# A change to a kernel

A Trainium2 kernel in Tile for eight cores. Each change is traced through the code before it is run; then its result is given, and at the end why.

## The inputs

From the reference program:

~~~python
kernel_name = 'mk_prb_d1_jaxref_r8_7519e2'
~~~

The reference program's inputs, by name, type and shape, before any split over the cores:

~~~text
L0_attn_x: bfloat16 [4, 1024, 128]
L0_attn_rby: bfloat16 [3]
L0_attn_Wq: bfloat16 [128, 128]
L0_attn_bq: bfloat16 [128]
L0_attn_Wk: bfloat16 [128, 128]
L0_attn_bk: bfloat16 [128]
L0_attn_Wv: bfloat16 [128, 128]
L0_attn_bv: bfloat16 [128]
L0_attn_Wo: bfloat16 [128, 128]
L0_attn_bo: bfloat16 [128]
L0_attn_ln_gamma: bfloat16 [128]
L0_attn_ln_beta: bfloat16 [128]
L0_ffn_gate_w: bfloat16 [128, 8]
L0_ffn_gate_b: bfloat16 [8]
L0_ffn_w1: bfloat16 [8, 128, 512]
L0_ffn_b1: bfloat16 [8, 512]
L0_ffn_w2: bfloat16 [8, 512, 128]
L0_ffn_b2: bfloat16 [8, 128]
~~~

## The kernel

This version passes the check below. Lines that stand in the diff are not repeated here, as marked.

~~~python
import math
from contextlib import ExitStack
import ml_dtypes
import numpy as np
import concourse.bass as bass
from concourse import mybir
from concourse.kernels.custom_comms.mesh import tile_mesh_allgather_device
F32 = mybir.dt.float32
BF16 = mybir.dt.bfloat16
I32 = mybir.dt.int32
U32 = mybir.dt.uint32
# ... lines 12 to 24 stand in the diff
    nc = tc.nc
    out = outs[0]
    v, s, g, pe_, sy = nc.vector, nc.scalar, nc.gpsimd, nc.tensor, nc.sync
    x = ins["L0_attn_x"]
    with ExitStack() as ctx:
        P1 = ctx.enter_context(tc.sbuf_pool(name="p1", bufs=1))
        WK = ctx.enter_context(tc.sbuf_pool(name="wk", bufs=2))
        PT = ctx.enter_context(tc.sbuf_pool(name="pt", bufs=4))
        HT = ctx.enter_context(tc.sbuf_pool(name="ht", bufs=3))
        SL = ctx.enter_context(tc.sbuf_pool(name="slow", bufs=1))
        psS = ctx.enter_context(tc.psum_pool(name="psS", bufs=2))
        psA = ctx.enter_context(tc.psum_pool(name="psA", bufs=1))
        psF = ctx.enter_context(tc.psum_pool(name="psF", bufs=3))
        def sb(shape, dt, name):
# ... lines 39 to 206 stand in the diff
            v.tensor_scalar(kb[:], kb[:], 1.0 / 1024.0, None, op0=ALU.mult)
            dk = sb([128, 1024], BF16, "dk")
            v.tensor_scalar(dk[:], KT[:], kb[:], None, op0=ALU.subtract)
            v.tensor_tensor(dk[:], dk[:], dk[:], op=ALU.mult)
            qq = sb([128, 512], BF16, "qq")
            v.tensor_tensor(qq[:], QT[:], QT[:], op=ALU.mult)
            qk = sb([128, 512], BF16, "qk")
            v.tensor_scalar(qk[:], QT[:], kb[:], None, op0=ALU.mult)
            mx = sb([128, 4], F32, "mx")
            yield
            for i, src in enumerate([dk[:, 0:512], dk[:, 512:1024], qq[:], qk[:]]):
                f = fbank()
                pe_.matmul(f[:], bd, src, start=True, stop=True)
                v.tensor_reduce(out=mx[:, i:i + 1], in_=f[:], op=ALU.max, axis=AX.X, apply_absolute_value=(i == 3))
                yield
            v.tensor_tensor(mx[:, 0:1], mx[:, 0:1], mx[:, 1:2], op=ALU.max)
            v.tensor_tensor(mx[:, 0:1], mx[:, 0:1], mx[:, 2:3], op=ALU.mult)
            v.tensor_scalar(mx[:, 0:1], mx[:, 0:1], SPREAD_LIMIT * SPREAD_LIMIT, None, op0=ALU.is_le)
            v.tensor_scalar(mx[:, 3:4], mx[:, 3:4], MEAN_LIMIT, None, op0=ALU.is_le)
            fl = sb([128, 1], BF16, "fl")
            v.tensor_tensor(fl[:], mx[:, 0:1], mx[:, 3:4], op=ALU.mult)
            f = fbank()
# ... lines 229 to 244 stand in the diff
                pe_.matmul(f[:, j * 8:j * 8 + 8], xnTo[:, j * 128:(j + 1) * 128], gw[:], start=True, stop=True)
            v.tensor_tensor(lg[:], f[:, 0:32].rearrange("p (j e) -> p j e", e=8),
                            gbias[:].unsqueeze(1).to_broadcast([128, 4, 8]), op=ALU.add)
            for j in range(4):
                m8 = WK.tile([128, 8], F32, name="m8")
                i8 = WK.tile([128, 8], U32, name="i8")
                f8 = WK.tile([128, 2], F32, name="f8")
                mk = WK.tile([128, 8], F32, name="mk")
                v.max(m8[:], lg[:, j])
                v.max_index(i8[:], m8[:], lg[:, j])
                v.tensor_copy(f8[:], i8[:, 0:2])
                v.tensor_scalar(mk[:], io8[:], f8[:, 0:1], None, op0=ALU.is_equal)
                v.scalar_tensor_tensor(mask[:, j], io8[:], f8[:, 1:2], mk[:], op0=ALU.is_equal, op1=ALU.max)
            v.tensor_copy(mpad[:, :, 0:8], mask[:])
            yield
            f = fbank((128, 4, 128), BF16)
            for j in range(4):
                pe_.transpose(f[:, j], mpad[:, j], idb)
            v.tensor_copy(maskT[:].rearrange("p (j q) -> p j q", j=4), f[:])
            f = fbank()
            for j in range(4):
                pe_.matmul(f[:, j * 128:(j + 1) * 128], maskT[:, j * 128:(j + 1) * 128], b2[:], start=True, stop=True)
            v.tensor_tensor(acc[:], acc[:], f[:].rearrange("p (j d) -> p j d", j=4), op=ALU.add)
            yield
            b1f = sb([128, 8, 4], F32, "b1f")
            v.tensor_copy(b1f[:], b1[:])
            for e in range(8):
                h1 = HT.tile([128, 4, 512], BF16, name="h1")
                for c in range(4):
                    f = fbank()
                    pe_.matmul(f[:], w1[:, e].rearrange("p (q c) -> p q c", c=4)[:, :, c], xnTo[:], start=True, stop=True)
                    v.tensor_scalar(h1[:, c], f[:], b1f[:, e, c:c + 1], 0.0, op0=ALU.add, op1=ALU.max)
                    yield
                f = fbank()
                for j in range(4):
                    for c in range(4):
                        pe_.matmul(f[:, j * 128:(j + 1) * 128], h1[:, c, j * 128:(j + 1) * 128], w2[:, e, c],
                                   start=(c == 0), stop=(c == 3))
                    if j < 3:
                        yield
                for j in range(4):
# ... lines 286 to 336 stand in the diff
        rs2 = sb([128, 4], F32, "rs2")
        OT = sb([128, 4, 128], BF16, "OT")
        def project(ci):
            j0, nj = CHUNKS[ci]
            last = ci == len(CHUNKS) - 1
            ot = fbank((128, 4, 128), BF16)
            yp = fbank((128, 4, 128))
            for j in range(nj):
                pe_.matmul(yp[:, j], hbT[:, (j0 + j) * 128:(j0 + j + 1) * 128], idb, start=True, stop=False)
                pe_.transpose(ot[:, j], O[:, j0 + j], idb)
                v.tensor_scalar(OT[:, j0 + j], ot[:, j], cols[:, 2:3], sc[:, 3:4], op0=ALU.add, op1=ALU.mult)
                pe_.matmul(yp[:, j], OT[:, j0 + j], wT[:, 3], start=False, stop=True)
                st2 = WK.tile([128, 6], F32, name="st2")
                v.bn_stats(st2[:], yp[:, j])
                v.bn_aggr(mv2[:, j0 + j], st2[:])
            js = slice(j0, j0 + nj)
            if last:
                s.activation(rs2[:, js], mv2[:, js, 1], ACT.Sqrt, bias=sc[:, 4:5])
            for j in range(nj):
                v.scalar_tensor_tensor(U[:, j0 + j], yp[:, j], mv2[:, j0 + j, 0:1], gam[:], op0=ALU.subtract, op1=ALU.mult)
# ... lines 357 to 363 stand in the diff
            every = sb([128, 8, nj, 128], BF16, "every%d" % ci)
            for j in range(nj):
                v.scalar_tensor_tensor(mine[:, j], U[:, j0 + j], rs2[:, j0 + j:j0 + j + 1], acc[:, j0 + j],
                                       op0=ALU.mult, op1=ALU.add)
            tile_mesh_allgather_device(tc, every[:].rearrange("p r j d -> p r (j d)"), mine[:].rearrange("p j d -> p (j d)"),
                                       "R p f -> S p R f", replica_groups=[list(range(8))])
            sy.dma_start(out=ov[:, 0:4, j0:j0 + nj], in_=every[:, 0:4])
# ... lines 371 to 385 stand in the diff
                    v.tensor_scalar(m[:], m[:], -1.0, None, op0=ALU.mult)
                    for c in range(2):
                        s.activation(pr[:, c * 512:(c + 1) * 512], sps[c][:], ACT.Exp, bias=m[:])
                    prT = SL.tile([128, 8, 128], BF16, name="prT")
                    for c in range(2):
                        tp = fbank((128, 4, 128), BF16)
                        for k in range(4):
                            pe_.transpose(tp[:, k], pr[:, (4 * c + k) * 128:(4 * c + k + 1) * 128], idb)
# ... lines 394 to 403 stand in the diff
                pe_.transpose(tp[:, j], Os[:, j], idb)
            v.tensor_scalar(OsT[:], tp[:], sc[:, 3:4], None, op0=ALU.mult)
# ... lines 406 to 454 stand in the diff
~~~

## The check

Each version is built for the chip and then run in the instruction-level simulator with its race detector on. The run must end, and the outputs must be finite and agree with the reference within bounds. A version can fail by a data race, a semaphore race, a deadlock, NaN or inf, wrong values, a read of memory that it has not written, or a refusal by the build. The simulator fills memory that was never written with NaN and refuses most reads of bytes that still belong to an earlier tile. Tile gives a tile its slot at its first write; tiles of one tag take their slots in the order in which the code first writes them, while other ready work may be reordered; a deadlock over slots is found when the kernel is built. The race detector takes semaphore waits and drains, with what follows from them, as order. Queue order serves between TensorE's matmuls and transposes, except in the row-tile case below; on another engine it does not order a compute instruction's write after an earlier compute instruction's read, whatever the distance. It also counts as data races, when nothing orders them, two engines on one PSUM bank and 32-partition quadrant, reads included; two matmuls from different row tiles of one tiling mode into one bank and quadrant; and two Pool instructions in which different Q7 cores both read or both write the same 16 partitions, the cores being counted from each operand's start partition. A wait on an engine's compute instruction covers its earlier compute instructions. Most reads of SBUF or PSUM bytes last written under another tensor's name are refused, padding included.

## Change 1, to the kernel above

~~~diff
--- before.py
+++ after.py
@@ -12,13 +12,14 @@
 ALU = mybir.AluOpType
 ACT = mybir.ActivationFunctionType
 AX = mybir.AxisListType
+EG = mybir.EngineType
 SHIFT = 35.0
 MEAN_LIMIT = 30.0
 SPREAD_LIMIT = 85.0
 EPS = 1e-5
 MAGIC = 0x5F3759DF
 CHUNKS = [(0, 3), (3, 1)]
-GUARD_AT = 12
+GUARD_AT = 16
 def input_shard_spec():
     return {"L0_attn_x": (("core_a", "core_b"), None, None)}
 def kernel(tc, ins, outs):
@@ -39,168 +40,243 @@
             return P1.tile(shape, dt, name=name)
         def fbank(shape=(128, 512), dt=F32):
             return psF.tile(list(shape), dt, name="f", tag="f")
+        p_idx = np.arange(128)
+        cst = np.zeros((128, 10), dtype=np.float32)
+        cst[:, 0] = 10000.0 ** (-2.0 * (2 * (p_idx // 2)) / 128.0) / (2.0 * math.pi)
+        cst[:, 1] = 768.0 + 0.25 * (p_idx % 2)
+        for i in range(8):
+            cst[:, 2 + i] = ((p_idx // 8) % 8 == i)
+        mats = np.concatenate([np.eye(128), (p_idx[:, None] // 8 == p_idx[None, :] // 8)], axis=1).astype(ml_dtypes.bfloat16)
+        cst_d, mats_d = nc.inline_tensor(cst, name="cst"), nc.inline_tensor(mats, name="mats")
+        own = nc.partition_id() % 2
+        oth = 1 - own
         xt = sb([128, 2, 4, 128], BF16, "xt")
-        xv = x[0].rearrange("(h p j) d -> p h j d", h=2, p=128, j=4)
-        sy.dma_start(out=xt[:, 0], in_=xv[:, 0])
-        s.dma_start(out=xt[:, 1], in_=xv[:, 1])
+        xtf = xt[:].rearrange("p h j d -> p (h j d)")
         rby = sb([128, 3], BF16, "rby")
-        g.dma_start(out=rby[:], in_=ins["L0_attn_rby"][None, :].to_broadcast([128, 3]))
-        p_idx = np.arange(128)
-        cst = np.zeros((128, 18), dtype=np.float32)
-        cst[:, 0] = 10000.0 ** (-2.0 * (2 * (p_idx // 2)) / 128.0) / (2.0 * math.pi)
-        cst[:, 1] = 0.25 * (p_idx % 2)
-        for i in range(16):
-            cst[:, 2 + i] = (p_idx // 8 == i)
-        ct = sb([128, 18], F32, "ct")
-        sy.dma_start(out=ct[:], in_=nc.inline_tensor(cst, name="cst")[:, :])
-        mats = np.concatenate([np.eye(128), (p_idx[:, None] // 8 == p_idx[None, :] // 8)], axis=1).astype(ml_dtypes.bfloat16)
+        ct = sb([128, 10], F32, "ct")
         cm = sb([128, 2, 128], BF16, "cm")
-        sy.dma_start(out=cm[:].rearrange("p a b -> p (a b)"), in_=nc.inline_tensor(mats, name="mats")[:, :])
-        idb, bd = cm[:, 0], cm[:, 1]
         wall = sb([128, 4, 128], BF16, "wall")
-        for i, n in enumerate(["Wk", "Wq", "Wv", "Wo"]):
-            sy.dma_start(out=wall[:, i], in_=ins["L0_attn_" + n][:, :])
-        pos = sb([128, 1024], F32, "pos")
-        g.iota(pos[:].rearrange("p (h j q) -> p h j q", h=2, j=4), pattern=[[512, 2], [1, 4], [4, 128]], base=0,
-               channel_multiplier=0, allow_small_or_imprecise_dtypes=True)
-        rows = sb([128, 128], BF16, "rows")
-        g.memset(rows[:], 0.0)
-        for i, n in enumerate(["bq", "bk", "bv", "bo"]):
-            g.dma_start(out=rows[i:i + 1, :], in_=ins["L0_attn_" + n][None, :])
-        V = sb([128, 8, 16, 9], BF16, "V")
-        g.memset(V[:, :, :, 8:9], 1.0)
-        ones = sb([128, 128], BF16, "ones")
-        g.memset(ones[:], 1.0)
-        io8 = sb([128, 8], F32, "io8")
-        g.iota(io8[:], pattern=[[1, 8]], base=0, channel_multiplier=0, allow_small_or_imprecise_dtypes=True)
-        mpad = sb([128, 4, 128], BF16, "mpad")
-        g.memset(mpad[:], 0.0)
-        b2 = sb([128, 128], BF16, "b2")
-        g.memset(b2[:], 0.0)
+        colb = sb([128, 4], BF16, "colb")
         w1 = sb([128, 8, 512], BF16, "w1")
         w2 = sb([128, 8, 4, 128], BF16, "w2")
-        for q in range(4):
-            sy.dma_start(out=w1[:, 2 * q:2 * q + 2], in_=ins["L0_ffn_w1"][2 * q:2 * q + 2].rearrange("e h f -> h e f"))
-            sy.dma_start(out=w2[:, 2 * q:2 * q + 2], in_=ins["L0_ffn_w2"][2 * q:2 * q + 2].rearrange("e (p c) h -> p e c h", c=4))
         b1 = sb([128, 8, 4], BF16, "b1")
-        with nc.allow_non_contiguous_dma(reason="small bias"):
-            g.dma_start(out=b1[:], in_=ins["L0_ffn_b1"].rearrange("e (p c) -> p e c", c=4))
         gw = sb([128, 8], BF16, "gw")
-        g.dma_start(out=gw[:], in_=ins["L0_ffn_gate_w"][:, :])
         gbias = sb([128, 8], BF16, "gbias")
-        g.dma_start(out=gbias[:], in_=ins["L0_ffn_gate_b"][None, :].to_broadcast([128, 8]))
         gb = sb([128, 2, 128], BF16, "gb")
-        g.dma_start(out=gb[:, 0], in_=ins["L0_attn_ln_gamma"][None, :].to_broadcast([128, 128]))
-        g.dma_start(out=gb[:, 1], in_=ins["L0_attn_ln_beta"][None, :].to_broadcast([128, 128]))
-        g.dma_start(out=b2[0:8, :], in_=ins["L0_ffn_b2"][:, :])
-        own = nc.partition_id() % 2
+        b2 = sb([128, 128], BF16, "b2")
+        pos = sb([128, 512], F32, "pos")
+        V = sb([128, 8, 16, 9], BF16, "V")
+        ones = sb([128, 128], BF16, "ones")
+        io8 = sb([128, 8], F32, "io8")
+        mpad = sb([128, 4, 128], BF16, "mpad")
         sc = sb([128, 8], F32, "sc")
         warm = sb([128, 2], F32, "warm")
-        v.memset(warm[:], 0.0)
-        s.activation(warm[:, 0:1], warm[:, 1:2], ACT.Sin)
-        pm = 0.1 * math.sin(2.0 * math.pi * 0.25)
-        v.tensor_scalar(sc[:, 0:1], rby[:, 2:3], pm, 1.0, op0=ALU.mult, op1=ALU.add)
-        v.reciprocal(sc[:, 0:1], sc[:, 0:1])
-        v.tensor_tensor(sc[:, 0:1], sc[:, 0:1], ct[:, 0:1], op=ALU.mult)
-        u = sb([128, 1024], F32, "u")
-        kk = sb([128, 1024], F32, "kk")
+        u = sb([128, 2, 512], F32, "u")
+        ph = sb([128, 2, 512], I32, "ph")
+        offs = sb([128, 2], F32, "offs")
         peT = sb([128, 1024], BF16, "peT")
-        big = 1.5 * 2.0 ** 23
-        for h in range(2):
-            sl = slice(h * 512, h * 512 + 512)
-            s.activation(u[:, sl], pos[:, sl], ACT.Identity, scale=sc[:, 0:1], bias=ct[:, 1:2])
-            v.tensor_scalar(kk[:, sl], u[:, sl], big, big, op0=ALU.add, op1=ALU.subtract)
-            g.tensor_tensor(u[:, sl], u[:, sl], kk[:, sl], op=ALU.subtract)
-            s.activation(peT[:, sl], u[:, sl], ACT.Sin, scale=6.283185)
-        s.activation(warm[:, 0:1], warm[:, 1:2], ACT.Exp)
-        def rsqrt(dst, var, eps, n, tag):
-            a = WK.tile([128, n], F32, name=tag + "a", tag=tag + "a")
-            na = WK.tile([128, n], F32, name=tag + "n", tag=tag + "n")
-            y = WK.tile([128, n], F32, name=tag + "y", tag=tag + "y")
-            t = WK.tile([128, n], F32, name=tag + "t", tag=tag + "t")
-            v.tensor_scalar(a[:], var, eps, None, op0=ALU.add)
-            v.tensor_scalar(na[:], var, eps, -0.5, op0=ALU.add, op1=ALU.mult)
-            v.tensor_scalar(t[:].bitcast(I32), a[:].bitcast(I32), 1, None, op0=ALU.logical_shift_right)
-            v.tensor_scalar(y[:].bitcast(I32), t[:].bitcast(I32), -1.0, float(MAGIC), op0=ALU.mult, op1=ALU.add)
-            for it in range(2):
-                v.tensor_tensor(t[:], y[:], y[:], op=ALU.mult)
-                v.tensor_tensor(t[:], t[:], na[:], op=ALU.mult)
-                v.scalar_tensor_tensor(dst if it == 1 else y[:], t[:], 1.5, y[:], op0=ALU.add, op1=ALU.mult)
         xn = sb([128, 2, 4, 128], BF16, "xn")
         rstd = sb([128, 8], F32, "rstd")
         nmr = sb([128, 8], F32, "nmr")
         mv = sb([128, 8, 2], F32, "mv")
-        for h in range(2):
-            hs = slice(h * 4, h * 4 + 4)
-            for j in range(4):
-                st = WK.tile([128, 6], F32, name="st%d" % (h * 4 + j))
-                v.bn_stats(st[:], xt[:, h, j])
-                v.bn_aggr(mv[:, h * 4 + j], st[:])
-            rsqrt(rstd[:, hs], mv[:, hs, 1], EPS, 4, "r1%d" % h)
-            v.scalar_tensor_tensor(nmr[:, hs], mv[:, hs, 0], -1.0, rstd[:, hs], op0=ALU.mult, op1=ALU.mult)
-            for j in range(4):
-                i = h * 4 + j
-                if j == 3:
-                    s.activation(xn[:, h, j], xt[:, h, j], ACT.Identity, scale=rstd[:, i:i + 1], bias=nmr[:, i:i + 1])
-                else:
-                    v.tensor_scalar(xn[:, h, j], xt[:, h, j], mv[:, i, 0:1], rstd[:, i:i + 1], op0=ALU.subtract, op1=ALU.mult)
-        v.tensor_scalar(sc[:, 1:2], rby[:, 0:1], 0.1, 1.0, op0=ALU.mult, op1=ALU.add)
-        v.scalar_tensor_tensor(sc[:, 1:2], rby[:, 1:2], 0.05, sc[:, 1:2], op0=ALU.mult, op1=ALU.add)
-        v.scalar_tensor_tensor(sc[:, 1:2], rby[:, 2:3], 0.15, sc[:, 1:2], op0=ALU.mult, op1=ALU.add)
-        tension = abs(1.0 - 1.0)
-        assert tension == 0.0
-        v.tensor_scalar(sc[:, 1:2], sc[:, 1:2], 1.0 / math.sqrt(8.0), None, op0=ALU.mult)
-        hm = ct[:, 2:18]
         wT = sb([128, 4, 128], BF16, "wT")
         cols = sb([128, 4], F32, "cols")
         sbq = sb([128, 1], F32, "sbq")
         sm0 = sb([128, 1], F32, "sm0")
-        xnT = sb([128, 1024], BF16, "xnT")
         hT = sb([128, 1024], BF16, "hT")
         KT = sb([128, 1024], BF16, "KT")
         QT = sb([128, 512], BF16, "QT")
-        QM = sb([128, 16, 512], BF16, "QM")
+        QP = sb([128, 8, 512], BF16, "QP")
         xnTo = sb([128, 512], BF16, "xnTo")
         hbT = sb([128, 512], BF16, "hbT")
-        xo = sb([128, 4, 128], BF16, "xo")
         acc = sb([128, 4, 128], F32, "acc")
         mask = sb([128, 4, 8], F32, "mask")
         maskT = sb([128, 512], BF16, "maskT")
         flagi = sb([128, 1], I32, "flagi")
         O = sb([128, 4, 128], BF16, "O")
         gam = sb([128, 128], F32, "gam")
-        wps = fbank((128, 4, 128), BF16)
-        for i in range(4):
-            pe_.transpose(wps[:, i], wall[:, i], idb)
-        s.copy(wT[:], wps[:])
-        rps = fbank((128, 128), BF16)
-        pe_.transpose(rps[:], rows[:], idb)
-        v.tensor_copy(cols[:], rps[:, 0:4])
-        v.tensor_tensor(sbq[:], cols[:, 0:1], sc[:, 1:2], op=ALU.mult)
-        v.tensor_tensor(sm0[:], hm[:, 0:1], sc[:, 1:2], op=ALU.mult)
-        kp = psS.tile([128, 2, 512], F32, name="sg")
-        for h in range(2):
-            tp = fbank((128, 4, 128), BF16)
-            for j in range(4):
-                pe_.transpose(tp[:, j], xn[:, h, j], idb)
-            sl = slice(h * 512, h * 512 + 512)
-            v.tensor_tensor(hT[:, sl], tp[:].rearrange("p j q -> p (j q)"), peT[:, sl], op=ALU.add)
-            s.copy(xnT[:, sl], tp[:].rearrange("p j q -> p (j q)"))
-            pe_.matmul(kp[:, h], wT[:, 0], hT[:, sl], start=True, stop=True)
-            s.activation(KT[:, sl], kp[:, h], ACT.Identity, bias=cols[:, 1:2])
-        qp = psS.tile([128, 2, 512], F32, name="sg")
-        pe_.matmul(qp[:, 0], wT[:, 1], hT[:, bass.ds(own * 512, 512)], start=True, stop=True)
-        v.tensor_scalar(QM[:, 0], qp[:, 0], cols[:, 0:1], sm0[:], op0=ALU.add, op1=ALU.mult)
-        s.activation(QT[:], qp[:, 0], ACT.Identity, scale=sc[:, 1:2], bias=sbq[:])
-        for i in range(1, 16):
-            g.tensor_scalar(QM[:, i], QT[:], hm[:, i:i + 1], 1.0, op0=ALU.mult, op1=ALU.mult)
-        for h in range(2):
-            vp = fbank((128, 4, 128))
-            for j in range(4):
-                k = h * 4 + j
-                pe_.matmul(vp[:, j], hT[:, k * 128:(k + 1) * 128], wT[:, 2], start=True, stop=True)
-            v.tensor_copy(V[:, h * 4:h * 4 + 4, :, 0:8], vp[:].rearrange("p j (h d) -> p j h d", d=8))
-        v.tensor_copy(xnTo[:], xnT[:, bass.ds(own * 512, 512)])
+        idb, bd = cm[:, 0], cm[:, 1]
+        hm = ct[:, 2:10]
+        def rsqrt_ops(dst, var, eps, n, tag):
+            a = WK.tile([128, n], F32, name=tag + "a", tag=tag + "a")
+            na = WK.tile([128, n], F32, name=tag + "n", tag=tag + "n")
+            y = WK.tile([128, n], F32, name=tag + "y", tag=tag + "y")
+            t = WK.tile([128, n], F32, name=tag + "t", tag=tag + "t")
+            ops = [
+                lambda: v.tensor_scalar(a[:], var, eps, None, op0=ALU.add),
+                lambda: v.tensor_scalar(na[:], var, eps, -0.5, op0=ALU.add, op1=ALU.mult),
+                lambda: v.tensor_scalar(t[:].bitcast(I32), a[:].bitcast(I32), 1, None, op0=ALU.logical_shift_right),
+                lambda: v.tensor_scalar(y[:].bitcast(I32), t[:].bitcast(I32), -1.0, float(MAGIC), op0=ALU.mult, op1=ALU.add),
+            ]
+            for it in range(2):
+                ops += [
+                    lambda: v.tensor_tensor(t[:], y[:], y[:], op=ALU.mult),
+                    lambda: v.tensor_tensor(t[:], t[:], na[:], op=ALU.mult),
+                    lambda d=(dst if it == 1 else y[:]): v.scalar_tensor_tensor(d, t[:], 1.5, y[:], op0=ALU.add, op1=ALU.mult),
+                ]
+            return ops
+        with tc.manual_schedule(engines={EG.PE, EG.Activation, EG.DVE, EG.Pool}):
+            xv = x[0].rearrange("(h p j) d -> p h j d", h=2, p=128, j=4)
+            with nc.allow_non_contiguous_dma(reason="small bias"):
+                sy.dma_start(out=xt[:, 0], in_=xv[:, 0])
+                s.dma_start(out=xt[:, 1], in_=xv[:, 1])
+                sy.dma_start(out=rby[:], in_=ins["L0_attn_rby"][None, :].to_broadcast([128, 3]))
+                s.dma_start(out=ct[:], in_=cst_d[:, :])
+                sy.dma_start(out=cm[:].rearrange("p a b -> p (a b)"), in_=mats_d[:, :])
+                for i, n in ((1, "q"), (0, "k")):
+                    sy.dma_start(out=wall[:, i], in_=ins["L0_attn_W" + n][:, :])
+                    sy.dma_start(out=colb[:, 1 - i:2 - i], in_=ins["L0_attn_b" + n][:].unsqueeze(1))
+                for i, n in ((2, "v"), (3, "o")):
+                    sy.dma_start(out=wall[:, i], in_=ins["L0_attn_W" + n][:, :])
+                    sy.dma_start(out=colb[:, i:i + 1], in_=ins["L0_attn_b" + n][:].unsqueeze(1))
+                for q in range(4):
+                    sy.dma_start(out=w1[:, 2 * q:2 * q + 2], in_=ins["L0_ffn_w1"][2 * q:2 * q + 2].rearrange("e h f -> h e f"))
+                    sy.dma_start(out=w2[:, 2 * q:2 * q + 2],
+                                 in_=ins["L0_ffn_w2"][2 * q:2 * q + 2].rearrange("e (p c) h -> p e c h", c=4))
+                g.iota(pos[:].rearrange("p (j q) -> p j q", j=4), pattern=[[1, 4], [4, 128]], base=0,
+                       channel_multiplier=0, allow_small_or_imprecise_dtypes=True)
+                g.memset(V[:, :, :, 8:9], 1.0)
+                pm = 0.1 * math.sin(2.0 * math.pi * 0.25)
+                v.memset(warm[:], 0.0)
+                s.activation(warm[:, 0:1], warm[:, 1:2], ACT.Sin)
+                def stats(dyn, k):
+                    for j in range(4):
+                        st = WK.tile([128, 6], F32, name="st%d" % (k * 4 + j))
+                        yield lambda st=st, j=j: v.bn_stats(st[:], xtf[:, bass.ds(dyn * 512 + j * 128, 128)])
+                        yield lambda st=st, j=j: v.bn_aggr(mv[:, k * 4 + j], st[:])
+                so = list(stats(own, 0))
+                for i in (0, 2, 1, 4, 3, 6, 5, 7):
+                    so[i]()
+                v.tensor_scalar(sc[:, 0:1], rby[:, 2:3], pm, 1.0, op0=ALU.mult, op1=ALU.add)
+                rs_own = rsqrt_ops(rstd[:, 0:4], mv[:, 0:4, 1], EPS, 4, "r10")
+                rs_oth = rsqrt_ops(rstd[:, 4:8], mv[:, 4:8, 1], EPS, 4, "r11")
+                st_o = list(stats(oth, 1))
+                rs_own[0]()
+                v.reciprocal(sc[:, 0:1], sc[:, 0:1])
+                rs_own[1]()
+                rs_own[2]()
+                v.tensor_tensor(sc[:, 0:1], sc[:, 0:1], ct[:, 0:1], op=ALU.mult)
+                rs_own[3]()
+                st_o[0]()
+                v.scalar_tensor_tensor(offs[:, 1:2], sc[:, 0:1], 512.0, ct[:, 1:2], op0=ALU.mult, op1=ALU.add)
+                v.tensor_copy(offs[:, 0:1], ct[:, 1:2])
+                s.activation(u[:, 0], pos[:], ACT.Identity, scale=sc[:, 0:1], bias=offs[:, bass.ds(own, 1)])
+                s.activation(u[:, 1], pos[:], ACT.Identity, scale=sc[:, 0:1], bias=offs[:, bass.ds(oth, 1)])
+                rs_own[4]()
+                st_o[2]()
+                rs_own[5]()
+                st_o[1]()
+                rs_own[6]()
+                st_o[4]()
+                rs_own[7]()
+                st_o[3]()
+                st_o[6]()
+                rs_own[8]()
+                v.tensor_scalar(ph[:, 0], u[:, 0].bitcast(I32), 18, 18, op0=ALU.logical_shift_left, op1=ALU.logical_shift_right)
+                rs_own[9]()
+                st_o[5]()
+                st_o[7]()
+                for j in range(4):
+                    v.tensor_scalar(xn[:, 0, j], xtf[:, bass.ds(own * 512 + j * 128, 128)], mv[:, j, 0:1], rstd[:, j:j + 1],
+                                    op0=ALU.subtract, op1=ALU.mult)
+                v.tensor_scalar(ph[:, 1], u[:, 1].bitcast(I32), 18, 18, op0=ALU.logical_shift_left, op1=ALU.logical_shift_right)
+                wps = fbank((128, 2, 128), BF16)
+                for i in range(2):
+                    pe_.transpose(wps[:, 1 - i], wall[:, 1 - i], idb)
+                s.copy(wT[:, 0:2], wps[:])
+                s.activation(peT[:, 0:512], ph[:, 0], ACT.Sin, scale=-6.283185 / 16384.0, bias=3.1415925)
+                s.activation(peT[:, 512:1024], ph[:, 1], ACT.Sin, scale=-6.283185 / 16384.0, bias=3.1415925)
+                s.activation(warm[:, 0:1], peT[:, 1023:1024], ACT.Exp)
+                tpo = fbank((128, 4, 128), BF16)
+                for j in range(4):
+                    pe_.transpose(tpo[:, j], xn[:, 0, j], idb)
+                rs_oth[0]()
+                v.tensor_scalar(sc[:, 1:2], rby[:, 0:1], 0.1, 1.0, op0=ALU.mult, op1=ALU.add)
+                rs_oth[1]()
+                rs_oth[2]()
+                v.scalar_tensor_tensor(sc[:, 1:2], rby[:, 1:2], 0.05, sc[:, 1:2], op0=ALU.mult, op1=ALU.add)
+                rs_oth[3]()
+                v.tensor_tensor(hT[:, 0:512], tpo[:].rearrange("p j q -> p (j q)"), peT[:, 0:512], op=ALU.add)
+                qp = fbank()
+                pe_.matmul(qp[:], wT[:, 1], hT[:, 0:512], start=True, stop=True)
+                kp = psS.tile([128, 2, 512], F32, name="sg")
+                pe_.matmul(kp[:, 0], wT[:, 0], hT[:, 0:512], start=True, stop=True)
+                v.scalar_tensor_tensor(sc[:, 1:2], rby[:, 2:3], 0.15, sc[:, 1:2], op0=ALU.mult, op1=ALU.add)
+                rs_oth[4]()
+                v.tensor_scalar(sc[:, 1:2], sc[:, 1:2], 1.0 / math.sqrt(8.0), None, op0=ALU.mult)
+                rs_oth[5]()
+                v.tensor_copy(cols[:, 0:2], colb[:, 0:2])
+                rs_oth[6]()
+                v.tensor_tensor(sm0[:], hm[:, 0:1], sc[:, 1:2], op=ALU.mult)
+                rs_oth[7]()
+                v.tensor_tensor(sbq[:], cols[:, 0:1], sc[:, 1:2], op=ALU.mult)
+                rs_oth[8]()
+                v.tensor_scalar(QP[:, 0], qp[:], cols[:, 0:1], sm0[:], op0=ALU.add, op1=ALU.mult)
+                s.activation(KT[:, 0:512], kp[:, 0], ACT.Identity, bias=cols[:, 1:2])
+                rs_oth[9]()
+                s.activation(QT[:], qp[:], ACT.Identity, scale=sc[:, 1:2], bias=sbq[:])
+                v.scalar_tensor_tensor(nmr[:, 4:8], mv[:, 4:8, 0], -1.0, rstd[:, 4:8], op0=ALU.mult, op1=ALU.mult)
+                for j in range(4):
+                    g.tensor_scalar(xn[:, 1, j], xtf[:, bass.ds(oth * 512 + j * 128, 128)], rstd[:, 4 + j:5 + j], nmr[:, 4 + j:5 + j],
+                                    op0=ALU.mult, op1=ALU.add)
+                wps2 = fbank((128, 2, 128), BF16)
+                for i in range(2):
+                    pe_.transpose(wps2[:, i], wall[:, 2 + i], idb)
+                v.tensor_copy(wT[:, 2:4], wps2[:])
+                v.tensor_copy(xnTo[:], tpo[:].rearrange("p j q -> p (j q)"))
+        groups = []
+        for ci, (j0, nj) in enumerate(CHUNKS):
+            per = max(1, 4 // nj)
+            groups += [(ci, i, kb, per) for i in range(8) for kb in range(0, 8, per)]
+        NG = len(groups)
+        ps_of, pt_of = {}, {}
+        def scores(n):
+            ci, i, kb, per = groups[n]
+            j0, nj = CHUNKS[ci]
+            t = ps_of.get(n)
+            if t is None:
+                t = psS.tile([128, 2, 512], F32, name="sg")
+            for k in range(per):
+                for hi in range(2):
+                    r = slice(hi * 64, hi * 64 + 64)
+                    pe_.matmul(t[:, hi, k * nj * 128:(k + 1) * nj * 128], KT[r, (kb + k) * 128:(kb + k + 1) * 128],
+                               QP[r, i, j0 * 128:(j0 + nj) * 128], start=True, stop=True)
+            ps_of[n] = t
+        with tc.manual_schedule(engines={EG.PE, EG.Activation, EG.DVE, EG.Pool}):
+            with nc.allow_non_contiguous_dma(reason="small bias"):
+                scores(0)
+                tpx = fbank((128, 4, 128), BF16)
+                for j in range(4):
+                    pe_.transpose(tpx[:, j], xn[:, 1, j], idb)
+                v.tensor_tensor(hT[:, 512:1024], tpx[:].rearrange("p j q -> p (j q)"), peT[:, 512:1024], op=ALU.add)
+                vps = []
+                for h in range(2):
+                    vp = fbank((128, 4, 128))
+                    if h == 1:
+                        kp2 = fbank()
+                        pe_.matmul(kp2[:], wT[:, 0], hT[:, 512:1024], start=True, stop=True)
+                        v.tensor_scalar(KT[:, 512:1024], kp2[:], cols[:, 1:2], None, op0=ALU.add)
+                    for j in range(4):
+                        k = h * 4 + j
+                        pe_.matmul(vp[:, j], hT[:, k * 128:(k + 1) * 128], wT[:, 2], start=True, stop=True)
+                    v.tensor_copy(V[:, h * 4:h * 4 + 4, :, 0:8], vp[:].rearrange("p j (h d) -> p j h d", d=8))
+                    if h == 0:
+                        scores(1)
+                v.tensor_copy(cols[:, 2:4], colb[:, 2:4])
+                for i in range(1, 3):
+                    g.tensor_scalar(QP[:, i], QT[:], hm[:, i:i + 1], 1.0, op0=ALU.mult, op1=ALU.mult)
+                g.memset(ones[:], 1.0)
+                g.iota(io8[:], pattern=[[1, 8]], base=0, channel_multiplier=0, allow_small_or_imprecise_dtypes=True)
+                g.memset(mpad[:], 0.0)
+                g.memset(b2[:], 0.0)
+                g.dma_start(out=gw[:], in_=ins["L0_ffn_gate_w"][:, :])
+                g.dma_start(out=gbias[:], in_=ins["L0_ffn_gate_b"][None, :].to_broadcast([128, 8]))
+                g.dma_start(out=b1[:], in_=ins["L0_ffn_b1"].rearrange("e (p c) -> p e c", c=4))
+                g.dma_start(out=gb[:, 0], in_=ins["L0_attn_ln_gamma"][None, :].to_broadcast([128, 128]))
+                g.dma_start(out=gb[:, 1], in_=ins["L0_attn_ln_beta"][None, :].to_broadcast([128, 128]))
+                g.dma_start(out=b2[0:8, :], in_=ins["L0_ffn_b2"][:, :])
+                for i in range(3, 8):
+                    g.tensor_scalar(QP[:, i], QT[:], hm[:, i:i + 1], 1.0, op0=ALU.mult, op1=ALU.mult)
         def guard():
             kb = sb([128, 1], F32, "kb")
             v.tensor_reduce(out=kb[:], in_=KT[:], op=ALU.add, axis=AX.X)
@@ -229,16 +305,15 @@
             pe_.matmul(f[:, 0:1], ones[:], fl[:], start=True, stop=True)
             v.tensor_copy(flagi[:], f[:, 0:1])
             yield
-            v.tensor_scalar(hbT[:], hT[:, bass.ds(own * 512, 512)], cols[:, 3:4], None, op0=ALU.add)
-            v.tensor_copy(xo[:].rearrange("p j d -> p (j d)"), xt[:].rearrange("p h j d -> p (h j d)")[:, bass.ds(own * 512, 512)])
+        def ffn():
+            v.tensor_scalar(hbT[:], hT[:, 0:512], cols[:, 3:4], None, op0=ALU.add)
             v.tensor_scalar(sc[:, 3:4], rby[:, 2:3], 0.1 * math.sin(2.0 * math.pi * 0.5), 1.0, op0=ALU.mult, op1=ALU.add)
             v.tensor_scalar(sc[:, 4:5], rby[:, 1:2], 0.1 * EPS, EPS, op0=ALU.mult, op1=ALU.add)
             v.tensor_scalar(sc[:, 5:6], rby[:, 0:1], 0.1, 1.0, op0=ALU.mult, op1=ALU.add)
             v.scalar_tensor_tensor(sc[:, 5:6], rby[:, 2:3], 0.05, sc[:, 5:6], op0=ALU.mult, op1=ALU.add)
             v.tensor_scalar(gam[:], gb[:, 0], sc[:, 5:6], None, op0=ALU.mult)
-            v.tensor_tensor(acc[:], xo[:], gb[:, 1:2, :].to_broadcast([128, 4, 128]), op=ALU.add)
+            v.tensor_tensor(acc[:], xtf[:, bass.ds(own * 512, 512)].rearrange("p (j d) -> p j d", j=4), gb[:, 1:2, :].to_broadcast([128, 4, 128]), op=ALU.add)
             yield
-        def ffn():
             lg = sb([128, 4, 8], F32, "lg")
             f = fbank()
             for j in range(4):
@@ -286,51 +361,34 @@
                     v.scalar_tensor_tensor(acc[:, j], f[:, j * 128:(j + 1) * 128], mask[:, j, e:e + 1], acc[:, j],
                                            op0=ALU.mult, op1=ALU.add)
                 yield
-        groups = []
-        for ci, (j0, nj) in enumerate(CHUNKS):
-            per = max(1, 4 // nj)
-            blocks = [(ci, h, kb) for h in range(16) for kb in range(8)]
-            groups += [blocks[n:n + 2 * per] for n in range(0, 128, 2 * per)]
-        NG = len(groups)
-        ps_of, pt_of = {}, {}
-        def scores(n):
-            ci = groups[n][0][0]
-            j0, nj = CHUNKS[ci]
-            per = max(1, 4 // nj)
-            t = ps_of.get(n)
-            if t is None:
-                t = psS.tile([128, 2, 512], F32, name="sg")
-            for b, (_, h, kb) in enumerate(groups[n]):
-                c0 = (b % per) * nj * 128
-                pe_.matmul(t[:, b // per, c0:c0 + nj * 128], KT[:, kb * 128:(kb + 1) * 128],
-                           QM[:, h, j0 * 128:(j0 + nj) * 128], start=True, stop=True)
-            ps_of[n] = t
         def probs(n):
-            nj = CHUNKS[groups[n][0][0]][1]
-            w = max(1, 4 // nj) * nj * 128
+            w = groups[n][3] * CHUNKS[groups[n][0]][1] * 128
             pt = PT.tile([128, 2, 512], BF16, name="pt")
             s.activation(pt[:, :, 0:w], ps_of[n][:, :, 0:w], ACT.Exp, bias=-SHIFT)
             pt_of[n] = pt
         avs = [None]
-        rden = sb([128, 4, 4], F32, "rden")
+        rden = sb([128, 2, 2, 4], F32, "rden")
         def pv(n):
             pt = pt_of[n]
-            for b, (ci, h, kb) in enumerate(groups[n]):
-                j0, nj = CHUNKS[ci]
-                per = max(1, 4 // nj)
-                hh = h % 4
-                if kb == 0 and hh == 0:
-                    avs[0] = psA.tile([128, 4, 4, 9], F32, name="av")
-                av = avs[0]
-                for j in range(nj):
-                    c0 = (b % per) * nj * 128 + j * 128
-                    pe_.matmul(av[:, hh, j], pt[:, b // per, c0:c0 + 128], V[:, kb, h],
-                               start=(kb == 0 and hh == 0 and j == 0), stop=(kb == 7), skip_group_check=True)
-                if kb == 7 and hh == 3:
-                    v.reciprocal(rden[:, :, 0:nj], av[:, :, 0:nj, 8])
+            ci, i, kb, per = groups[n]
+            j0, nj = CHUNKS[ci]
+            if kb == 0 and i % 2 == 0:
+                avs[0] = psA.tile([128, 2, 2, 4, 9], F32, name="av")
+            av = avs[0]
+            for k in range(per):
+                for hi in range(2):
                     for j in range(nj):
-                        v.tensor_tensor(O[:, j0 + j, (h - 3) * 8:(h + 1) * 8].rearrange("p (g d) -> p g d", d=8),
-                                        av[:, :, j, 0:8], rden[:, :, j:j + 1].to_broadcast([128, 4, 8]), op=ALU.mult)
+                        c = k * nj * 128 + j * 128
+                        pe_.matmul(av[:, i % 2, hi, j], pt[:, hi, c:c + 128], V[:, kb + k, hi * 8 + i],
+                                   start=(kb + k == 0 and i % 2 == 0 and hi == 0 and j == 0), stop=(kb + k == 7),
+                                   skip_group_check=True)
+            if kb + per == 8 and i % 2 == 1:
+                v.reciprocal(rden[:, :, :, 0:nj], av[:, :, :, 0:nj, 8])
+                for hi in range(2):
+                    c = hi * 64 + (i - 1) * 8
+                    v.tensor_tensor(O[:, j0:j0 + nj, c:c + 16].rearrange("p j (g d) -> p g j d", d=8),
+                                    av[:, :, hi, 0:nj, 0:8], rden[:, :, hi, 0:nj].unsqueeze(3).to_broadcast([128, 2, nj, 8]),
+                                    op=ALU.mult)
         ov = out.rearrange("b s d -> (b s) d").rearrange("(r p j) d -> p r j d", r=8, p=128, j=4)
         U = sb([128, 4, 128], F32, "U")
         mv2 = sb([128, 4, 2], F32, "mv2")
@@ -357,7 +415,8 @@
             if last:
                 v.reciprocal(rs2[:, js], rs2[:, js])
             else:
-                rsqrt(rs2[:, js], mv2[:, js, 1], sc[:, 4:5], nj, "r2")
+                for op in rsqrt_ops(rs2[:, js], mv2[:, js, 1], sc[:, 4:5], nj, "r2"):
+                    op()
         def send(ci):
             j0, nj = CHUNKS[ci]
             mine = sb([128, nj, 128], BF16, "mine%d" % ci)
@@ -371,15 +430,22 @@
             s.dma_start(out=ov[:, 4:8, j0:j0 + nj], in_=every[:, 4:8])
         def slow_path():
             Os = SL.tile([128, 4, 128], BF16, name="Os")
-            for h in range(16):
-                for j in range(4):
+            Osf = Os[:].rearrange("p j d -> p (j d)")
+            QPf = QP[:].rearrange("p i q -> p (i q)")
+            Vf = V[:].rearrange("p k h d -> p k (h d)")
+            with tc.For_i(0, 32, 1) as ij:
+                i, j = ij // 4, ij % 4
+                qs = SL.tile([128, 128], BF16, name="qs")
+                v.tensor_copy(qs[:], QPf[:, bass.ds(ij * 128, 128)])
+                for hi in range(2):
+                    r = slice(hi * 64, hi * 64 + 64)
                     m2 = SL.tile([128, 2], F32, name="m2")
                     m = SL.tile([128, 1], F32, name="m")
                     pr = SL.tile([128, 1024], BF16, name="pr")
                     sps = []
                     for c in range(2):
                         sp = fbank()
-                        pe_.matmul(sp[:], QM[:, h, j * 128:(j + 1) * 128], KT[:, c * 512:(c + 1) * 512], start=True, stop=True)
+                        pe_.matmul(sp[:], qs[r, :], KT[r, c * 512:(c + 1) * 512], start=True, stop=True)
                         v.tensor_reduce(out=m2[:, c:c + 1], in_=sp[:], op=ALU.max, axis=AX.X)
                         sps.append(sp)
                     v.tensor_tensor(m[:], m2[:, 0:1], m2[:, 1:2], op=ALU.max)
@@ -394,10 +460,10 @@
                         v.tensor_copy(prT[:, 4 * c:4 * c + 4], tp[:])
                     op = fbank()
                     for k in range(8):
-                        pe_.matmul(op[:, 0:9], prT[:, k], V[:, k, h], start=(k == 0), stop=(k == 7))
+                        pe_.matmul(op[:, 0:9], prT[:, k], Vf[:, k, bass.ds(i * 9 + hi * 72, 9)], start=(k == 0), stop=(k == 7))
                     rr = SL.tile([128, 1], F32, name="rr")
                     v.reciprocal(rr[:], op[:, 8:9])
-                    v.tensor_scalar(Os[:, j, h * 8:h * 8 + 8], op[:, 0:8], rr[:], None, op0=ALU.mult)
+                    v.tensor_scalar(Osf[:, bass.ds(j * 128 + i * 8 + hi * 64, 8)], op[:, 0:8], rr[:], None, op0=ALU.mult)
             OsT = SL.tile([128, 4, 128], BF16, name="OsT")
             tp = fbank((128, 4, 128), BF16)
             for j in range(4):
@@ -406,49 +472,39 @@
             f = fbank()
             pe_.matmul(f[:], wT[:, 3], OsT[:].rearrange("p j q -> p (j q)"), start=True, stop=True)
             v.tensor_tensor(hbT[:], hbT[:], f[:], op=ALU.add)
-            v.memset(QM[:], 0.0)
-            for k in range(8):
-                v.memset(V[:, k, :, 0:8], 0.0)
+            v.memset(QP[:], 0.0)
+            v.memset(V[:, :, :, 0:8], 0.0)
             v.memset(O[:], 0.0)
         gd, bg = guard(), ffn()
-        first = CHUNKS[0]
-        n_first = sum(1 for gr in groups if gr[0][0] == 0)
-        scores(0)
-        scores(1)
-        for n in range(NG):
+        n_first = sum(1 for gr in groups if gr[0] == 0)
+        for n in range(0, NG, 2):
+            if n == GUARD_AT:
+                for _ in gd:
+                    pass
+                flag = nc.values_load(flagi[0:1, 0:1], min_val=0, max_val=128)
+                with tc.If(flag < 128):
+                    slow_path()
+                    scores(n)
+                    scores(n + 1)
             probs(n)
-            if n < GUARD_AT:
+            probs(n + 1)
+            with tc.manual_schedule(engines={EG.PE}):
                 if n + 2 < NG:
                     scores(n + 2)
+                    scores(n + 3)
                 pv(n)
-                next(gd, None)
-                if n >= 8:
+                pv(n + 1)
+                if n < GUARD_AT:
+                    next(gd, None)
+                    next(gd, None)
+                if n >= 4:
                     next(bg, None)
-            else:
-                if n == GUARD_AT:
-                    pv(n)
-                    for _ in gd:
-                        pass
-                    flag = nc.values_load(flagi[0:1, 0:1], min_val=0, max_val=128)
-                    with tc.If(flag < 128):
-                        slow_path()
-                        scores(n + 1)
-                        av = avs[0]
-                        for hh in range(4):
-                            for j in range(first[1]):
-                                pe_.matmul(av[:, hh, j], ones[:], V[:, 0, hh], start=(hh == 0 and j == 0), stop=False,
-                                           skip_group_check=True)
-                    scores(n + 2)
-                else:
-                    if n + 2 < NG:
-                        scores(n + 2)
-                    pv(n)
-                next(bg, None)
-                if n == n_first:
-                    project(0)
-                if n == NG - 5:
-                    for _ in bg:
-                        pass
-                    send(0)
+                    next(bg, None)
+            if n == n_first + 2:
+                project(0)
+            if n == NG - 6:
+                for _ in bg:
+                    pass
+                send(0)
         project(1)
         send(1)
~~~

### Trace

1. The diff in order.
 - Constants: `EG` is added, `GUARD_AT` goes 12 to 16, and `cst` shrinks to 10 columns with 768 + 0.25 in column 1.
 - Prologue: moved under `manual_schedule`. Token halves are reordered own first through `own` and `oth`, biases load through `colb`, phase goes through `ph`, and `rsqrt` becomes `rsqrt_ops`.
 - Scores: `QM` (16 masks) becomes `QP` (8). `scores` uses 64-row operands and writes `t[:, hi]`.
 - Guard/FFN: the `hbT`, `sc` and `acc` setup moves into `ffn`, and `xo` goes.
 - `pv`: `av` becomes [2,2,4,9], `rden` becomes [2,2,4].
 - `slow_path`: a `For_i` of 32 trips with `qs`. The accumulator repair goes.
 - Main loop: two groups per trip. `project(0)` runs at n=66 and `send(0)` at n=74.

2. Phase arithmetic. `u = pos*sc + offs` sits near 768, in [512, 1024), where an fp32 step is 2^(9-23) = 2^-14. The low 14 bits are then the fraction of a turn, and shifting by 18 each way keeps exactly those. The largest nominal phase is about 1023/(2π) = 163, so 768+163 = 931 stays in the binade. `Sin` with `scale=-6.283185 / 16384.0, bias=3.1415925` gives sin(π−θ) = sin θ with its argument inside ±π. The error is near 4e-4 rad, below bf16 rounding. The shifts work on int32 on both sides, raw-bit mode in the Trainium skill's VectorE scalar-operand page, on a 32-bit lane. This closes.

3. Are the halves consistent? `pos` counts j+4q, as `xv` lays tokens out. `offs[:,0]` is h=0 and `offs[:,1]` adds 512*sc, so indexing by `own` and `oth` matches `xtf` at `own*512+j*128`. `mv` 0:4 is own, 4:8 other. KT and V both take the order of `hT`, so the key permutation cancels in attention. The list order (0,2,1,4,3,6,5,7) runs each `bn_stats` before its `bn_aggr`, and `st_o` also runs all eight before `rs_oth[0]`. `rsqrt_ops` returns 4+6 = 10 operations and each list is called 0 to 9; the changing destination is bound by `d=`. This closes.

4. Who writes `cols` and `wT`? `colb` gets q in 0, k in 1, v in 2, o in 3, the old order. `cols[:, 0:2]` is copied before `sbq` and `QP[:, 0]`; `cols[:, 2:4]` before `ffn`. `wT` 0:2 comes from `wps`, 2:4 from `wps2`, before the V matmuls. `ones`, `mpad`, `io8` and `b2` are filled before the first FFN or guard step, `b2` by memset then DMA under Tile's dependency. Nothing is read unwritten.

5. Can the fixed orders deadlock over slots? psF has three. `wps`, `tpo` and `qp` fill them; `wps2` needs `wps`, read by `s.copy(wT[:, 0:2], wps[:])` earlier in the code. `tpx` needs `tpo` or `qp`, both read earlier. `vp` for h=0 is copied out before `vp` and `kp2` of h=1. In psS, `kp` and `scores(0)` take the two slots; `scores(1)` needs `kp`, released by the KT activation. Every wait points to an earlier line, so no cycle arises.

6. Scores and row tiles. With hi=0 rows 0:64 write `t[:, 0]`, with hi=1 rows 64:128 write `t[:, 1]`. 512 fp32 make exactly one 2 KiB bank, so the two row tiles use different banks. The PSUM page of the Trainium skill forbids two row tiles only in one bank and quadrant. Slots are 4 KiB, so each bank always gets the same row tile; `kp` is full-array and is read before reuse. Mask `(p//8)%8 == i`, cut to half hi, selects head hi*8+i. Widths: chunk 0 uses 384, chunk 1 uses 4*128 = 512, matching `w` in `probs`. PSUM totals 4+1+3 = 8 banks.

7. `pv`. n=0: i=0, kb=0 starts `av`; one `start` at hi=0, j=0 clears the bank bits and later columns overwrite on first touch. n=15 is i=1, kb=7: reciprocal and O writes. The O column is hi*64+(i-1)*8 with g over two heads, right for heads hi*8+i-1 and hi*8+i. n=64: chunk 1, per=4, `kb + per == 8` at the odd group. `av` is 2*2*4*9*4 = 576 bytes. Operands have three free dims, one PSUM input. This closes.

8. The guard at n=16. Guard needs seven `next` calls and gets two per trip from n=0, so it is done by n=6. `ffn`'s first part runs at n=4, so `hbT` and `sc[:, 3:4]` exist for `slow_path`. All of i=0 and 1 are out of `av` by n=15, and group 16 starts a new `av` with `start`; no repair is needed. Scores 16 and 17 were already written at n=14; inside the `If` they are rewritten in the same banks by the same row tiles. QP, the V values and O are zeroed, so denominators stay positive through the ones column.

9. `slow_path` indices. `ij*128` = i*512+j*128 in QP; `i*9+hi*72+9` ends at 144; `j*128+i*8+hi*64+8` ends at 512. `qs` and KT share rows. psF banks change row tile between hi=0 and hi=1, but the reduce and Exp that read `sp` must end first, so semaphores order that. `Os` is first written inside the loop and read after it; its tag has one tile, so no slot is contested.

10. Late loop. Does `project(0)` run out of psF? By n=66 `ffn` has had 64 calls: three setup and 61 expert steps, 61 = 7*8+5. Step five of expert 7 leaves one `f` open. `ot` and `yp` take the other two, exactly three, and `project` asks for no more. At n=68 and 70 `f` finishes. O for chunk 0 ends at n=62. `send(0)` at n=74 follows draining `bg`. NG is 64+16 = 80; n=78 skips `scores(80)`. All special n are even.

11. New operands. Pool reads `xtf`, `rstd` and `nmr`, all SBUF, the two scalars both fp32. `qp` is read by VectorE and ScalarE; Tile serializes a same-bank pair within a tensor. Pool operands all start at partition 0. `offs[:, bass.ds(own, 1)]` as an activation bias has a register-held address; the Trainium skill does not say whether that is refused, and nothing printed shows a refusal. SBUF shrinks: QP halves QM, `xnT` and `xo` go.

12. No fault follows from the code. The riskiest new access is the pair of 64-row score matmuls, closed by `t[:, hi, ...]` putting each row tile in its own bank; next is psF at n=66, which fits exactly. The residual doubt is the dynamic bias and the loop inside the `If`. The forecast is a pass.

Verdict before the run: it passes the check (chance of passing: 77 in 100).

### Result

The version passed the check.

## Why change 1 passed

A near version read memory that it had not written, or went out of bounds:

~~~text
concourse.bass_interp.WorkerFailure: Worker process crashed during simulation: 1 (exit code 1), 2 (exit code 1), 3 (exit code 1), 4 (exit code 1), 5 (exit code 1), 6 (exit code 1), 7 (exit code 1), 8 (exit code 1)
Worker 1 raised RuntimeError: Attempt to read data for sbuf tensor acc_163 (id: 44) accessed memory that's uninitialized
(The other workers' errors are in this exception's `raised`, and on stderr.)
~~~

From that version to this one:

~~~diff
--- before.py
+++ after.py
@@ -306,4 +306,5 @@
             v.tensor_copy(flagi[:], f[:, 0:1])
             yield
+        def ffn():
             v.tensor_scalar(hbT[:], hT[:, 0:512], cols[:, 3:4], None, op0=ALU.add)
             v.tensor_scalar(sc[:, 3:4], rby[:, 2:3], 0.1 * math.sin(2.0 * math.pi * 0.5), 1.0, op0=ALU.mult, op1=ALU.add)
@@ -314,5 +315,4 @@
             v.tensor_tensor(acc[:], xtf[:, bass.ds(own * 512, 512)].rearrange("p (j d) -> p j d", j=4), gb[:, 1:2, :].to_broadcast([128, 4, 128]), op=ALU.add)
             yield
-        def ffn():
             lg = sb([128, 4, 8], F32, "lg")
             f = fbank()
~~~

The easiest break is the first use of `acc`. `ffn` adds to it in place: `v.tensor_tensor(acc[:], acc[:], f[:].rearrange(...), op=ALU.add)`. In this version the same generator writes it first, with `v.tensor_tensor(acc[:], xtf[...]..., gb[:, 1:2, :]..., op=ALU.add)`, in the part before its first `yield`. That part runs at the first `next(bg, None)`, at n=4. The in-place add is the third call, at n=6, so the write comes first in program order whatever the pace of `guard`.

The near version kept those lines in `guard`, behind its sixth `yield`, and two generators then shared one order. `guard` gets two calls at n=0, 2 and 4, so the sixth call stops just after `flagi`, and the `acc` write waits for the seventh, at n=6. `ffn` gets its first two calls at n=4, and in that version the second already reaches the in-place add. It is therefore traced before any write, with no writer to wait for. The message names `acc_163` as uninitialized; it does not name the reader, which is likely this add.

The rule is in the code and the check: Tile orders conflicting accesses as traced, and the simulator refuses most reads of unwritten memory. A chip run of either version: not run.

The trace in hindsight. The forecast was right. Step 8 came nearest: it counted seven `next` calls for `guard`, ending at n=6, and placed `ffn`'s first part at n=4, so that `hbT` and `sc[:, 3:4]` exist for `slow_path`. It did not follow `acc`, the buffer that failed in the near version, nor compare the two generators' calls. Recounts agree: 80 groups, `project(0)` at n=66 after 64 `ffn` calls (3 plus 61, 61 = 7*8+5), `send(0)` at n=74, 576 bytes of `av`. The pass settles step 11's doubt about the register-held bias address as far as build and simulator go. The doubt about the loop inside the `If` is settled only for its build, as no output shows that the arm was taken.

To carry over. When setup lines move between generators that a loop advances at different rates, count the `next` calls of each and check that the first write of every buffer is traced before its first read.
